# A change to a kernel

A Trainium2 kernel in Tile for eight cores. Each change is traced through the code before it is run; then its result is given, and at the end why.

## The inputs

From the reference program:

~~~python
kernel_name = 'mk_seq_postln_d1_jaxref_r8_846206'
~~~

The reference program's inputs, by name, type and shape, before any split over the cores:

~~~text
L0_attn_X: bfloat16 [2, 1024, 256]
L0_attn_ln_g: bfloat16 [256]
L0_attn_ln_b: bfloat16 [256]
L0_attn_Wq: bfloat16 [256, 256]
L0_attn_bq: bfloat16 [256]
L0_attn_Wk: bfloat16 [256, 256]
L0_attn_bk: bfloat16 [256]
L0_attn_Wv: bfloat16 [256, 256]
L0_attn_bv: bfloat16 [256]
L0_attn_Wo: bfloat16 [256, 256]
L0_attn_bo: bfloat16 [256]
L0_ffn_U: bfloat16 [8, 256, 64]
L0_ffn_V: bfloat16 [8, 64, 256]
L0_ffn_W1: bfloat16 [256, 256]
L0_ffn_b1: bfloat16 [256]
L0_ffn_W2: bfloat16 [256, 8]
L0_ffn_b2: bfloat16 [8]
~~~

## The kernel

This version passes the check below.

~~~python
import concourse.bass as bass
import concourse.tile as tile
from concourse import mybir
F32 = mybir.dt.float32
BF16 = mybir.dt.bfloat16
I32 = mybir.dt.int32
ALU = mybir.AluOpType
ACTF = mybir.ActivationFunctionType
AX = mybir.AxisListType
SHIFT = 28.0
NEG = -1.0e30
def input_shard_spec():
    return {"L0_attn_X": ("core_a", None, None)}
def kernel(tc, ins, outs):
    nc = tc.nc
    X = ins["L0_attn_X"]
    out = outs[0]
    with tc.sbuf_pool(name="cst", bufs=1) as cst, tc.sbuf_pool(name="wk", bufs=2) as wk, \
            tc.sbuf_pool(name="pp", bufs=4) as pp, \
            tc.psum_pool(name="ps_s", bufs=2) as ps_s, tc.psum_pool(name="ps_m", bufs=2) as ps_m, \
            tc.psum_pool(name="ps_a", bufs=2) as ps_a, \
            tc.manual_schedule(engines={mybir.EngineType.PE, mybir.EngineType.Pool}):
        def T(shape, dt, name):
            return cst.tile(shape, dt, name=name)
        x2 = X[0, :, :]
        xT = [T([128, 2, 512], BF16, "xT%d" % n) for n in range(2)]
        xr = [T([128, 4, 256], BF16, "xr%d" % n) for n in range(2)]
        xo = T([128, 2, 1, 256], BF16, "xo")
        wq = T([128, 2, 256], BF16, "wq")
        wkk = T([128, 2, 256], BF16, "wkk")
        wv = T([128, 2, 256], BF16, "wv")
        wo = T([128, 2, 256], BF16, "wo")
        w1 = T([128, 2, 256], BF16, "w1")
        w2 = T([128, 2, 8], BF16, "w2")
        u_sb = T([128, 2, 8, 64], BF16, "u_sb")
        vT = T([128, 2, 512], BF16, "vT")
        g = T([128, 2], BF16, "g")
        b = T([128, 2], BF16, "b")
        bq = T([128, 2], BF16, "bq")
        bv = T([128, 2], BF16, "bv")
        b1 = T([128, 2], BF16, "b1")
        bo = T([1, 256], BF16, "bo")
        b2 = T([1, 8], BF16, "b2")
        def wap(n):
            return ins[n].rearrange("(t p) e -> p t e", p=128)
        def vap(n):
            return ins[n].rearrange("(t p) -> p t", p=128)
        def xr_load(n):
            nc.scalar.dma_start(out=xr[n][:], in_=x2[512 * n:512 * (n + 1), :].rearrange("(t p) d -> p t d", p=128))
        nc.gpsimd.dma_start(out=g[:], in_=vap("L0_attn_ln_g"))
        xr_load(0)
        nc.sync.dma_start(out=wkk[:], in_=wap("L0_attn_Wk"))
        nc.sync.dma_start_transpose(out=xT[0][:], in_=x2[0:512, :])
        nc.scalar.dma_start(out=wq[:], in_=wap("L0_attn_Wq"))
        nc.scalar.dma_start(out=wv[:], in_=wap("L0_attn_Wv"))
        nc.scalar.preload_act_table_set("natural_log_exp_and_others")
        onesb = T([128, 128], BF16, "onesb")
        ident = T([128, 128], BF16, "ident")
        cen = T([128, 2, 128], BF16, "cen")
        negt = T([128, 132], BF16, "negt")
        Lw = T([128, 132], BF16, "Lw")
        L = T([128, 128], BF16, "L")
        pidx = T([128, 1], I32, "pidx")
        m_eo = T([128, 2], F32, "m_eo")
        eps = T([128, 1], F32, "eps")
        ones48 = T([128, 48], BF16, "ones48")
        vp = T([128, 8, 8, 48], BF16, "vp")
        gf = T([128, 2], F32, "gf")
        gd = T([128, 2], BF16, "gd")
        gq = T([128, 2, 256], BF16, "gq")
        gv = T([128, 2, 256], BF16, "gv")
        nc.vector.memset(onesb[:], 1.0)
        nc.vector.memset(cen[:, 1, :], -1.0 / 256)
        nc.vector.memset(eps[:], 1e-5)
        nc.vector.memset(ones48[:], 1.0)
        nc.vector.memset(ones48[:, 16:32], 0.0)
        nc.gpsimd.iota(pidx[:], pattern=[[0, 1]], base=0, channel_multiplier=1)
        nc.gpsimd.affine_select(out=ident[:], in_=onesb[:], pattern=[[-1, 128]], compare_op=ALU.is_equal,
                                fill=0.0, base=0, channel_multiplier=1)
        nc.gpsimd.dma_start(out=b[:], in_=vap("L0_attn_ln_b"))
        nc.gpsimd.dma_start(out=bq[:], in_=vap("L0_attn_bq"))
        nc.gpsimd.tensor_scalar(out=cen[:, 0, :], in0=ident[:], scalar1=-1.0 / 256, scalar2=None, op0=ALU.add)
        nc.gpsimd.memset(negt[:], NEG)
        for r in range(4):
            nc.gpsimd.affine_select(out=Lw[32 * r:32 * r + 32, :], in_=negt[32 * r:32 * r + 32, :], pattern=[[1, 132]],
                                    compare_op=ALU.is_gt, fill=0.0, base=-3, channel_multiplier=-4)
        nc.gpsimd.memset(vp[:, 0:4, :, 16:32], 0.0)
        nc.gpsimd.dma_start(out=bv[:], in_=vap("L0_attn_bv"))
        nc.gpsimd.dma_start(out=b1[:], in_=vap("L0_ffn_b1"))
        nc.gpsimd.memset(vp[:, 4:8, :, 16:32], 0.0)
        nc.gpsimd.dma_start(out=bo[:], in_=ins["L0_attn_bo"][:].unsqueeze(0))
        nc.gpsimd.dma_start(out=w2[:], in_=wap("L0_ffn_W2"))
        nc.gpsimd.dma_start(out=b2[:], in_=ins["L0_ffn_b2"][:].unsqueeze(0))
        b1f = T([128, 2], F32, "b1f")
        nc.gpsimd.tensor_copy(out=b1f[:], in_=b1[:])
        xr_load(1)
        nc.sync.dma_start_transpose(out=xT[1][:], in_=x2[512:1024, :])
        nc.sync.dma_start(out=wo[:], in_=wap("L0_attn_Wo"))
        pid_sp = nc.sync.partition_id()
        c_sp = pid_sp % 4
        nc.sync.dma_start(
            out=xo[:],
            in_=x2.rearrange("(h p c) d -> p h c d", h=2, c=4)[:, :, bass.ds(c_sp, 1), :],
        )
        for t in range(2):
            nc.sync.dma_start(out=u_sb[:, t, :, :], in_=ins["L0_ffn_U"].rearrange("k (t p) r -> t p k r", p=128)[t])
        nc.sync.dma_start(out=w1[:], in_=wap("L0_ffn_W1"))
        nc.sync.dma_start_transpose(out=vT[:], in_=ins["L0_ffn_V"].rearrange("k r d -> (k r) d"))
        st = T([128, 8, 6], F32, "st")
        mv = T([128, 8, 2], F32, "mv")
        rk = T([128, 8], F32, "rk")
        rhi = T([128, 8], BF16, "rhi")
        rlo = T([128, 8], BF16, "rlo")
        lnv = T([128, 8], F32, "lnv")
        def stats_dve(ts):
            for t in ts:
                nc.vector.bn_stats(out=st[:, t, :], in_=xr[t // 4][:, t % 4, :])
            for t in ts:
                nc.vector.bn_aggr(out=mv[:, t, :], in_=st[:, t, :])
        def stats_act(n):
            s = slice(4 * n, 4 * n + 4)
            nc.scalar.activation(out=lnv[:, s], in_=mv[:, s, 1], func=ACTF.Ln, bias=eps[:, 0:1])
            nc.scalar.activation(out=rk[:, s], in_=lnv[:, s], func=ACTF.Exp, scale=-0.5)
        def split(n):
            s = slice(4 * n, 4 * n + 4)
            nc.vector.tensor_copy(out=rhi[:, s], in_=rk[:, s])
            nc.vector.tensor_tensor(out=rlo[:, s], in0=rk[:, s], in1=rhi[:, s], op=ALU.subtract)
        def stile():
            return ps_s.tile([128, 2, 512], F32, name="s")
        def mtile(shape, dt=F32):
            return ps_m.tile(shape, dt, name="m")
        def atile():
            return ps_a.tile([128, 512], F32, name="acc")
        ck = T([128, 2, 256], BF16, "ck")
        cq = T([128, 2, 256], BF16, "cq")
        cv = T([128, 2, 256], BF16, "cv")
        kT = T([128, 2, 1024], BF16, "kT")
        qm = T([128, 2, 2, 256], BF16, "qm")
        cqv = T([128, 2], F32, "cqv")
        pbv = T([128, 2], F32, "pbv")
        cvb = T([128, 2], BF16, "cvb")
        def rB(n, p):
            for i in range(2):
                for t in range(4):
                    nc.tensor.matmul(p[:, 128 * t:128 * (t + 1)],
                                     lhsT=(rhi, rlo)[i][:, 4 * n + t:4 * n + t + 1].broadcast_to([128, 128]), rhs=ident[:],
                                     start=i == 0 and t == 0, stop=i == 1, skip_group_check=True)
        def kmm(n, T_, dst):
            for kt in range(2):
                nc.tensor.matmul(dst, lhsT=ck[:, kt, 128 * T_:128 * (T_ + 1)], rhs=xT[n][:, kt, :], start=kt == 0, stop=kt == 1)
        def qmm(h, T_, dst):
            for kt in range(2):
                nc.tensor.matmul(dst, lhsT=cq[:, kt, 128 * T_:128 * (T_ + 1)],
                                 rhs=xT[h][:, kt, :].rearrange("p (i c) -> p c i", c=4)[:, bass.ds(c_pe, 1), :],
                                 start=kt == 0, stop=kt == 1)
        def vmm(t, dst):
            for kt in range(2):
                nc.tensor.matmul(dst, lhsT=xT[t // 4][:, kt, 128 * (t % 4):128 * (t % 4 + 1)], rhs=cv[:, kt, :],
                                 start=kt == 0, stop=kt == 1)
        def vevac(t, src, eng):
            dst = vp[:, t, :, :].rearrange("p a (e x) -> p a e x", x=16)[:, :, 0:3:2, :]
            src = src.rearrange("p (a e d) -> p a e d", e=2, d=16)
            if eng is nc.scalar:
                nc.scalar.mul(out=dst, in_=src, mul=rk[:, t:t + 1])
            else:
                eng.tensor_scalar(out=dst, in0=src, scalar1=rk[:, t:t + 1], scalar2=None, op0=ALU.mult)
        def qevac(h, q, rbs):
            qt = wk.tile([128, 2, 128], F32, name="qt")
            qb = wk.tile([128, 2, 128], BF16, name="qb")
            rown = rbs.rearrange("p (i c) -> p c i", c=4)[:, bass.ds(c_dve, 1), :]
            nc.vector.tensor_tensor(out=qt[:], in0=q, in1=rown.broadcast_to([128, 2, 128]), op=ALU.mult)
            nc.vector.tensor_scalar(out=qb[:, 0, :], in0=qt[:, 0, :], scalar1=cqv[:, 0:1], scalar2=None, op0=ALU.add)
            if True:
                nc.vector.tensor_scalar(out=qb[:, 1, :], in0=qt[:, 1, :], scalar1=cqv[:, 1:2], scalar2=None, op0=ALU.add)
            for e in range(2):
                nc.vector.tensor_scalar(out=qm[:, :, e, 128 * h:128 * (h + 1)], in0=qb[:], scalar1=m_eo[:, e:e + 1],
                                        scalar2=None, op0=ALU.mult)
        def dummy(dst, n, width=512):
            for _ in range(n):
                nc.tensor.matmul(dst[:, 0:width], lhsT=onesb[:], rhs=onesb[:, 0:1].broadcast_to([128, width]), start=True, stop=True)
        with tc.manual_schedule(engines={mybir.EngineType.DVE, mybir.EngineType.Activation}):
            sA, sB = stile(), stile()
            dummy(sA[:, 1, :], 10)
            pid_pe = nc.tensor.partition_id()
            c_pe = pid_pe % 4
            pid_dve = nc.vector.partition_id()
            c_dve = pid_dve % 4
            nc.vector.tensor_scalar(out=pidx[:], in0=pidx[:], scalar1=16, scalar2=None, op0=ALU.bitwise_and)
            nc.vector.tensor_scalar(out=m_eo[:, 0:1], in0=pidx[:], scalar1=0.0, scalar2=None, op0=ALU.is_equal)
            nc.vector.tensor_scalar(out=m_eo[:, 1:2], in0=pidx[:], scalar1=0.0, scalar2=None, op0=ALU.is_gt)
            nc.vector.tensor_copy(out=gf[:], in_=g[:])
            nc.vector.tensor_scalar(out=gd[:], in0=g[:], scalar1=1.0 / 256, scalar2=None, op0=ALU.mult)
            pc_k = atile()
            for kt in range(2):
                nc.tensor.matmul(pc_k[:, 0:256], lhsT=gd[:, kt:kt + 1].broadcast_to([128, 128]), rhs=wkk[:, kt, :],
                                 start=kt == 0, stop=kt == 1)
            dummy(sA[:, 1, :], 3)
            stats_dve(range(4))
            stats_act(0)
            def gam(dst, src):
                for t in range(2):
                    nc.vector.tensor_scalar(out=dst[:, t, :], in0=src[:, t, :], scalar1=gf[:, t:t + 1], scalar2=None, op0=ALU.mult)
            def center(dst, src, ps):
                pc = ps.rearrange("p (m e) -> p m e", m=2)
                for mt in range(2):
                    for kt in range(2):
                        nc.tensor.matmul(pc[:, mt, :], lhsT=cen[:, 0 if mt == kt else 1, :], rhs=src[:, kt, :],
                                         start=kt == 0, stop=kt == 1)
                nc.scalar.copy(out=dst[:], in_=pc)
            gam(gq, wq)
            for t in range(2):
                nc.vector.scalar_tensor_tensor(out=ck[:, t, :], in0=wkk[:, t, :], scalar=gf[:, t:t + 1], in1=pc_k[:, 0:256],
                                               op0=ALU.mult, op1=ALU.subtract)
            center(cq, gq, sA[:, 0, :])
            split(0)
            gam(gv, wv)
            kmm(0, 0, sB[:, 0, :])
            rb0, rbs0 = atile(), T([128, 512], F32, "rbs0")
            rB(0, rb0)
            nc.scalar.copy(out=rbs0[:], in_=rb0[:])
            pcv = mtile([128, 512])
            center(cv, gv, pcv[:])
            pb = mtile([128, 4])
            for i, w in enumerate((wq, wv)):
                for T_ in range(2):
                    for kt in range(2):
                        nc.tensor.matmul(pb[:, 2 * i + T_:2 * i + T_ + 1], lhsT=w[:, kt, 128 * T_:128 * (T_ + 1)], rhs=b[:, kt:kt + 1],
                                         start=kt == 0, stop=kt == 1)
            pq0 = atile()
            pq0v = pq0[:, 0:256].rearrange("p (t i) -> p t i", t=2)
            for T_ in range(2):
                qmm(0, T_, pq0v[:, T_:T_ + 1, :])
            nc.vector.tensor_copy(out=L[:].unsqueeze(1), in_=Lw[:, bass.ds(3 - c_dve, 128)].unsqueeze(1))
            nc.vector.tensor_tensor(out=cqv[:], in0=pb[:, 0:2], in1=bq[:], op=ALU.add)
            nc.vector.tensor_copy(out=pbv[:], in_=pb[:, 2:4])
            nc.vector.tensor_tensor(out=kT[:, 0, 0:512], in0=sB[:, 0, :], in1=rbs0[:], op=ALU.mult)
            qevac(0, pq0v, rbs0[:])
            pv = [mtile([128, 2, 256]), None]
            for j in range(2):
                vmm(j, pv[0][:, j, :])
            kt1 = mtile([128, 512])
            kmm(0, 1, kt1[:])
            pv[1] = atile()[:].rearrange("p (a b) -> p a b", a=2)
            for j in range(2):
                vmm(2 + j, pv[1][:, j, :])
            for t in range(2):
                vevac(t, pv[0][:, t, :], nc.scalar)
            for t in range(2):
                vevac(2 + t, pv[1][:, t, :], nc.vector)
            nc.vector.tensor_tensor(out=kT[:, 1, 0:512], in0=kt1[:], in1=rbs0[:], op=ALU.mult)
            stats_dve(range(4, 8))
        uT = T([128, 4, 256], BF16, "uT")
        rbs1 = T([128, 512], F32, "rbs1")
        pq1 = []
        def f_qmm1():
            pq1.append(mtile([128, 2, 128]))
            for T_ in range(2):
                qmm(1, T_, pq1[0][:, T_:T_ + 1, :])
        def f_rb1():
            stats_act(1)
            split(1)
            nc.vector.tensor_tensor(out=cvb[:], in0=pbv[:], in1=bv[:], op=ALU.add)
            p = mtile([128, 512])
            rB(1, p)
            nc.vector.tensor_copy(out=rbs1[:], in_=p[:])
            qevac(1, pq1[0][:], rbs1[:])
        def f_k1(T_):
            def f():
                pk = mtile([128, 512])
                kmm(1, T_, pk[:])
                nc.vector.tensor_tensor(out=kT[:, T_, 512:1024], in0=pk[:], in1=rbs1[:], op=ALU.mult)
            return f
        def f_v1(tt):
            def f():
                pv = mtile([128, 2, 256])
                for j in range(2):
                    vmm(2 * tt + j, pv[:, j, :])
                for j in range(2):
                    vevac(2 * tt + j, pv[:, j, :], nc.vector)
            return f
        def f_u(jj):
            def f():
                pu = mtile([128, 2, 256], BF16)
                for j in range(2):
                    for dt in range(2):
                        nc.tensor.transpose(pu[:, j, 128 * dt:128 * (dt + 1)],
                                            u_sb[:, dt, 4 * jj + 2 * j:4 * jj + 2 * j + 2, :].rearrange("p k r -> p (k r)"), ident[:])
                nc.vector.tensor_copy(out=uT[:, 2 * jj:2 * jj + 2, :], in_=pu[:])
            return f
        yo = [T([128, 256], BF16, "y0"), T([128, 256], BF16, "y1")]
        avs = [T([128, 2, 128], BF16, "av%d" % h) for h in range(2)]
        recs = [T([128, 2, 128], F32, "rec%d" % h) for h in range(2)]
        pairs = []
        order = [(0, T_, e, 0) for T_ in range(2) for e in range(2)]
        order += [(1, T_, e, c) for c in range(2) for T_ in range(2) for e in range(2)]
        for h, T_, e, c in order:
            segs, off = [], 0
            for t in range(4 * c, 4 * c + 4):
                c0 = 32 * (t - 4 * h) if t // 4 == h else 0
                segs.append((t, c0, 128 - c0, off))
                off += 128 - c0
            pairs.append((h, T_, e, segs, off, e == 0 and c == 0, e == 1 and c == h))
        S_t, P_t, acc_t = {}, {}, {}
        def emit_S(k, rp):
            h, T_, e, segs, width, first, last = pairs[k]
            if rp == 0:
                P_t[k] = pp.tile([128, 4, 512], BF16, name="P")
            S = stile()
            if k > 0 and rp == 0:
                dummy(S[:, 0, :], 1, 256 if width == 512 else 160)
            for (t, c0, w, off) in segs:
                diag = t // 4 == h
                for rr in range(2):
                    r = 2 * rp + rr
                    nc.tensor.matmul(S[:, rr, off:off + w], lhsT=kT[32 * r:32 * r + 32, T_, 128 * t:128 * (t + 1)],
                                     rhs=qm[32 * r:32 * r + 32, T_, e, 128 * h + c0:128 * h + c0 + w],
                                     start=True, stop=not diag, skip_group_check=True)
                if diag:
                    for rr in range(2):
                        r = 2 * rp + rr
                        nc.tensor.matmul(S[:, rr, off:off + 32], lhsT=L[32 * r:32 * r + 32, :],
                                         rhs=ident[32 * r:32 * r + 32, 32 * r:32 * r + 32], start=False, stop=True,
                                         skip_group_check=True)
            nc.scalar.activation(out=P_t[k][:, 2 * rp:2 * rp + 2, 0:width], in_=S[:, :, 0:width], func=ACTF.Exp,
                                 scale=0.25, bias=-SHIFT)
        def emit_PV(k):
            h, T_, e, segs, width, first, last = pairs[k]
            if first:
                acc_t[h, T_] = atile()
            acc = acc_t[h, T_]
            P = P_t[k]
            for (t, c0, w, off) in segs:
                for o in range(2):
                    for r in range(4):
                        lhsT = vp[:, t, 4 * T_ + r, 16 * e:16 * e + 32] if o == 0 else ones48[:, 16 * e:16 * e + 32]
                        nc.tensor.matmul(acc[32 * r:32 * r + 32, 128 * o + c0:128 * o + c0 + w], lhsT=lhsT, rhs=P[:, r, off:off + w],
                                         start=first and t == 0 and o == 0, stop=True, skip_group_check=True,
                                         tile_position=(0, 32 * r))
        def fin(h, T_):
            def f():
                acc = acc_t[h, T_]
                nc.vector.reciprocal(out=recs[h][:, T_, :], in_=acc[:, 128:256])
                nc.vector.tensor_tensor(out=avs[h][:, T_, :], in0=acc[:, 0:128], in1=recs[h][:, T_, :], op=ALU.mult)
            return f
        def ln(src, dst, nm, bias):
            s6 = wk.tile([128, 6], F32, name=nm + "s")
            m2 = wk.tile([128, 2], F32, name=nm + "m")
            l = wk.tile([128, 1], F32, name=nm + "l")
            r = wk.tile([128, 1], F32, name=nm + "r")
            nc.vector.bn_stats(out=s6[:], in_=src)
            nc.vector.bn_aggr(out=m2[:], in_=s6[:])
            nc.scalar.activation(out=l[:], in_=m2[:, 1:2], func=ACTF.Ln, bias=bias)
            nc.scalar.activation(out=r[:], in_=l[:], func=ACTF.Exp, scale=-0.5)
            nc.vector.tensor_scalar(out=dst, in0=src, scalar1=m2[:, 0:1], scalar2=r[:, 0:1],
                                    op0=ALU.subtract, op1=ALU.mult)
        def tail(h):
            def pm(big=False):
                if h == 1 and big:
                    return stile()[:, 0, :]
                return mtile([128, 512])[:]
            po = pm(True)[:, 0:256]
            x1 = wk.tile([128, 256], BF16, name="x1")
            x1T = wk.tile([128, 2, 128], BF16, name="x1T")
            hT = wk.tile([128, 2, 128], BF16, name="hT")
            nm = wk.tile([128, 1], F32, name="nm")
            ex = wk.tile([128, 8], BF16, name="ex")
            es = wk.tile([128, 1], F32, name="es")
            ee = wk.tile([128, 1], F32, name="ee")
            x1e = wk.tile([128, 256], BF16, name="x1e")
            vxs = wk.tile([128, 512], F32, name="vxs")
            vx = wk.tile([128, 4, 128], BF16, name="vx")
            def s0():
                nc.tensor.matmul(po, lhsT=ident[:], rhs=xo[:, h, 0, :], start=True, stop=False)
                for T_ in range(2):
                    nc.tensor.matmul(po, lhsT=cvb[:, T_:T_ + 1].broadcast_to([128, 128]), rhs=wo[:, T_, :], start=False, stop=False)
                nc.tensor.matmul(po, lhsT=onesb[0:1, :], rhs=bo[:], start=False, stop=False)
            def s1():
                for T_ in range(2):
                    nc.tensor.matmul(po, lhsT=avs[h][:, T_, :], rhs=wo[:, T_, :], start=False, stop=T_ == 1)
                ln(po, x1[:], "l1", eps[:, 0:1])
            def s2():
                pt = mtile([128, 2, 128], BF16)
                for dt in range(2):
                    nc.tensor.transpose(pt[:, dt, :], x1[:, 128 * dt:128 * (dt + 1)], ident[:])
                nc.vector.tensor_copy(out=x1T[:], in_=pt[:])
            def s3():
                ph = [pm(True)[:, 0:128], pm()[:, 0:128]]
                for mt in range(2):
                    for kt in range(2):
                        nc.tensor.matmul(ph[mt], lhsT=w1[:, kt, 128 * mt:128 * (mt + 1)], rhs=x1T[:, kt, :],
                                         start=kt == 0, stop=kt == 1)
                    if h == 1 and mt == 1:
                        nc.scalar.activation(out=hT[:, mt, :], in_=ph[mt], func=ACTF.Relu, bias=b1f[:, mt:mt + 1])
                    else:
                        nc.vector.tensor_scalar(out=hT[:, mt, :], in0=ph[mt], scalar1=b1f[:, mt:mt + 1], scalar2=0.0,
                                                op0=ALU.add, op1=ALU.max)
            def s4():
                pl = mtile([128, 8])
                nc.tensor.matmul(pl[:], lhsT=onesb[0:1, :], rhs=b2[:], start=True, stop=False)
                for mt in range(2):
                    nc.tensor.matmul(pl[:], lhsT=hT[:, mt, :], rhs=w2[:, mt, :], start=False, stop=mt == 1)
                pvx = pm(True)
                for j in range(4):
                    for kt in range(2):
                        nc.tensor.matmul(pvx[:, 128 * j:128 * (j + 1)], lhsT=vT[:, kt, 128 * j:128 * (j + 1)], rhs=x1T[:, kt, :],
                                         start=kt == 0, stop=kt == 1)
                nc.vector.tensor_reduce(out=nm[:], in_=pl[:], axis=AX.X, op=ALU.max, negate=True)
                nc.scalar.activation(out=ex[:], in_=pl[:], func=ACTF.Exp, bias=nm[:])
                if h == 0:
                    nc.vector.tensor_copy(out=vxs[:], in_=pvx)
                else:
                    nc.scalar.copy(out=vxs[:], in_=pvx)
                nc.vector.tensor_reduce(out=es[:], in_=ex[:], axis=AX.X, op=ALU.add)
                nc.vector.tensor_scalar(out=x1e[:], in0=x1[:], scalar1=es[:], scalar2=None, op0=ALU.mult)
                nc.vector.scalar_tensor_tensor(out=ee[:], in0=es[:], scalar=1e-5, in1=es[:], op0=ALU.mult, op1=ALU.mult)
            peb = []
            def s5():
                p = mtile([128, 512])
                peb.append(p)
                for k in range(8):
                    nc.tensor.matmul(p[64 * (k % 2):64 * (k % 2) + 64, 128 * (k // 2):128 * (k // 2 + 1)],
                                     lhsT=ex[:, k:k + 1].broadcast_to([128, 64]),
                                     rhs=ident[:], start=True, stop=True, skip_group_check=True)
                for jj in range(2):
                    nc.vector.tensor_tensor(out=vx[:, 2 * jj:2 * jj + 2, :].rearrange("p a b -> p (a b)"),
                                            in0=p[:, 256 * jj:256 * (jj + 1)], in1=vxs[:, 256 * jj:256 * (jj + 1)], op=ALU.mult)
            def s6():
                pf = pm(True)[:, 0:256]
                nc.tensor.matmul(pf, lhsT=ident[:], rhs=x1e[:], start=True, stop=False)
                for j in range(4):
                    nc.tensor.matmul(pf, lhsT=vx[:, j, :], rhs=uT[:, j, :], start=False, stop=j == 3)
                ln(pf, yo[h][:], "l2", ee[:, 0:1])
            return [s0, s1, s2, s3, s4, s5, s6]
        tails = {}
        def start_tail(h, n):
            def f():
                tails[h] = tail(h)
                for i in range(n):
                    tails[h][i]()
            return f
        def st_(h, i):
            return lambda: tails[h][i]()
        def f_dummy(n, width=512):
            def f():
                d = mtile([128, 512])
                dummy(d, n, width)
            return f
        fillA = {}
        fillB = {0: [f_qmm1], 1: [f_rb1], 3: [fin(0, 0)], 4: [f_k1(0)], 5: [f_v1(2), fin(0, 1)], 6: [f_v1(3), start_tail(0, 2)],
                 7: [f_k1(1), f_u(0)], 8: [f_u(1), st_(0, 2)], 9: [fin(1, 0), st_(0, 3)], 10: [st_(0, 4)], 11: [fin(1, 1), st_(0, 5)]}
        N = len(pairs)
        emit_S(0, 0)
        emit_S(0, 1)
        for k in range(N):
            if k + 1 < N:
                emit_S(k + 1, 0)
            for f in fillA.get(k, []):
                f()
            if k + 1 < N:
                emit_S(k + 1, 1)
            if k == N - 1:
                start_tail(1, 1)()
            emit_PV(k)
            for f in fillB.get(k, []):
                f()
        tails[0][6]()
        tails[1][1]()
        for i in range(2, 7):
            tails[1][i]()
        ev = [T([128, 8, 256], BF16, "ev0"), T([128, 8, 256], BF16, "ev1")]
        with tc.collective(replica_groups=[list(range(8))], shared_outs=[ev[0][:], ev[1][:]], sems=2) as cc:
            for h in range(2):
                inc = cc.remote_dma_broadcast_einops(ev[h][:], yo[h][:], remote_sem=cc.sems[h], repeat="R p f -> S p R f")
                cc.wait_inc(cc.sems[h], inc, acquire=[ev[h][:]])
        for h in range(2):
            dst = out.rearrange("b (h p c) d -> h p b (c d)", h=2, p=128, c=4)[h]
            (nc.sync if h == 0 else nc.scalar).dma_start(out=dst, in_=ev[h][:].rearrange("p (b c) d -> p b (c d)", b=2))
~~~

## The check

Each version is built for the chip and then run in the instruction-level simulator with its race detector on. The run must end, and the outputs must be finite and agree with the reference within bounds. A version can fail by a data race, a semaphore race, a deadlock, NaN or inf, wrong values, a read of memory that it has not written, or a refusal by the build. The simulator fills memory that was never written with NaN and refuses most reads of bytes that still belong to an earlier tile. Tile gives a tile its slot at its first write; tiles of one tag take their slots in the order in which the code first writes them, while other ready work may be reordered; a deadlock over slots is found when the kernel is built.

## Change 1, to the kernel above

~~~diff
--- before.py
+++ after.py
@@ -8,7 +8,10 @@
 ACTF = mybir.ActivationFunctionType
 AX = mybir.AxisListType
 SHIFT = 28.0
+FB_ENGINES = (mybir.EngineType.PE, mybir.EngineType.DVE, mybir.EngineType.Activation)
 NEG = -1.0e30
+SUM_MIN, SUM_MAX = 1.0e-30, 1.0e30
+ALL_OK = 0x47000000
 def input_shard_spec():
     return {"L0_attn_X": ("core_a", None, None)}
 def kernel(tc, ins, outs):
@@ -19,7 +22,7 @@
             tc.sbuf_pool(name="pp", bufs=4) as pp, \
             tc.psum_pool(name="ps_s", bufs=2) as ps_s, tc.psum_pool(name="ps_m", bufs=2) as ps_m, \
             tc.psum_pool(name="ps_a", bufs=2) as ps_a, \
-            tc.manual_schedule(engines={mybir.EngineType.PE, mybir.EngineType.Pool}):
+            tc.manual_schedule(engines={mybir.EngineType.PE, mybir.EngineType.Pool, mybir.EngineType.DVE, mybir.EngineType.Activation}):
         def T(shape, dt, name):
             return cst.tile(shape, dt, name=name)
         x2 = X[0, :, :]
@@ -178,7 +181,7 @@
         def dummy(dst, n, width=512):
             for _ in range(n):
                 nc.tensor.matmul(dst[:, 0:width], lhsT=onesb[:], rhs=onesb[:, 0:1].broadcast_to([128, width]), start=True, stop=True)
-        with tc.manual_schedule(engines={mybir.EngineType.DVE, mybir.EngineType.Activation}):
+        if True:
             sA, sB = stile(), stile()
             dummy(sA[:, 1, :], 10)
             pid_pe = nc.tensor.partition_id()
@@ -308,6 +311,8 @@
             S = stile()
             if k > 0 and rp == 0:
                 dummy(S[:, 0, :], 1, 256 if width == 512 else 160)
+                if k in (3, 4):
+                    dummy(S[:, 0, :], 2)
             for (t, c0, w, off) in segs:
                 diag = t // 4 == h
                 for rr in range(2):
@@ -353,7 +358,8 @@
             nc.scalar.activation(out=r[:], in_=l[:], func=ACTF.Exp, scale=-0.5)
             nc.vector.tensor_scalar(out=dst, in0=src, scalar1=m2[:, 0:1], scalar2=r[:, 0:1],
                                     op0=ALU.subtract, op1=ALU.mult)
-        def tail(h):
+        shares = {}
+        def tail(h, share=None):
             def pm(big=False):
                 if h == 1 and big:
                     return stile()[:, 0, :]
@@ -365,10 +371,12 @@
             nm = wk.tile([128, 1], F32, name="nm")
             ex = wk.tile([128, 8], BF16, name="ex")
             es = wk.tile([128, 1], F32, name="es")
-            ee = wk.tile([128, 1], F32, name="ee")
-            x1e = wk.tile([128, 256], BF16, name="x1e")
             vxs = wk.tile([128, 512], F32, name="vxs")
-            vx = wk.tile([128, 4, 128], BF16, name="vx")
+            if share is None:
+                share = (wk.tile([128, 1], F32, name="ee"), wk.tile([128, 256], BF16, name="x1e"),
+                         wk.tile([128, 4, 128], BF16, name="vx"))
+            ee, x1e, vx = share
+            shares[h] = share
             def s0():
                 nc.tensor.matmul(po, lhsT=ident[:], rhs=xo[:, h, 0, :], start=True, stop=False)
                 for T_ in range(2):
@@ -431,6 +439,67 @@
                     nc.tensor.matmul(pf, lhsT=vx[:, j, :], rhs=uT[:, j, :], start=False, stop=j == 3)
                 ln(pf, yo[h][:], "l2", ee[:, 0:1])
             return [s0, s1, s2, s3, s4, s5, s6]
+        ok = [T([128, 2, 128], BF16, "ok%d" % h) for h in range(2)]
+        okn = [T([1, 1], F32, "okn%d" % h) for h in range(2)]
+        flag = {}
+        def guard(h, T_):
+            def f():
+                a = wk.tile([128, 128], F32, name="ga")
+                c = wk.tile([128, 128], F32, name="gc")
+                rec = recs[h][:, T_, :]
+                nc.gpsimd.tensor_scalar(out=a[:], in0=rec, scalar1=1.0 / SUM_MAX, scalar2=None, op0=ALU.is_ge)
+                nc.gpsimd.tensor_scalar(out=c[:], in0=rec, scalar1=1.0 / SUM_MIN, scalar2=None, op0=ALU.is_le)
+                nc.gpsimd.tensor_tensor(out=ok[h][:, T_, :], in0=a[:], in1=c[:], op=ALU.mult)
+            return f
+        def guard_sum(h):
+            def f():
+                p = mtile([1, 256])
+                nc.tensor.matmul(p[:], lhsT=onesb[:, 0:1], rhs=ok[h][:].rearrange("p a b -> p (a b)"), start=True, stop=True)
+                nc.vector.tensor_reduce(out=okn[h][:], in_=p[:], axis=AX.X, op=ALU.add)
+                flag[h] = nc.values_load(okn[h][:].bitcast(I32), engines=FB_ENGINES, min_val=0, max_val=ALL_OK,
+                                         skip_runtime_bounds_check_because="the count of a 0/1 tile lies in its bounds")
+            return f
+        xnm, xsm, xP, xPT = T([128, 1], F32, "xnm"), T([128, 1], F32, "xsm"), T([128, 2, 512], BF16, "xP"), T([128, 4, 128], BF16, "xPT")
+        zr, mk = T([128, 256], BF16, "zr"), T([128, 4, 128], BF16, "mk")
+        def exact(h):
+            nc.vector.memset(zr[:, 0:128], 1.0)
+            nc.vector.memset(zr[:, 128:256], 0.0)
+            for t in range(4):
+                p = mtile([128, 512])
+                nc.tensor.matmul(p[:, 0:128], lhsT=ident[32 * t:32 * t + 32, :], rhs=L[32 * t:32 * t + 32, :], start=True, stop=False)
+                nc.tensor.matmul(p[:, 0:128], lhsT=zr[32 * t:32 * t + 1, 128 - 32 * t:256 - 32 * t], rhs=negt[32 * t:32 * t + 1, 0:128],
+                                 start=False, stop=True)
+                nc.vector.tensor_copy(out=mk[:, t, :], in_=p[:, 0:128])
+            acc = atile()
+            for T_ in range(2):
+                for r in range(4):
+                    R = slice(32 * r, 32 * r + 32)
+                    for e in range(2):
+                        S = stile() if h else mtile([128, 1, 512])
+                        for c in range(h + 1):
+                            nc.tensor.matmul(S[:, c, :], lhsT=qm[R, T_, e, 128 * h:128 * h + 128], rhs=kT[R, T_, 512 * c:512 * c + 512],
+                                             start=True, stop=c < h)
+                        nc.tensor.matmul(S[:, h, :], lhsT=ident[:], rhs=mk[:].rearrange("p a b -> p (a b)"), start=False, stop=True)
+                        nm, sm, P, PT = xnm, xsm, xP, xPT
+                        nc.vector.tensor_reduce(out=nm[:], in_=S[:, 0:h + 1, :].rearrange("p a b -> p (a b)"), axis=AX.X, op=ALU.max,
+                                                negate=True)
+                        nc.vector.tensor_scalar(out=nm[:], in0=nm[:], scalar1=0.25, scalar2=None, op0=ALU.mult)
+                        for c in range(h + 1):
+                            nc.scalar.activation(out=P[:, c, :], in_=S[:, c, :], func=ACTF.Exp, scale=0.25, bias=nm[:])
+                        Pf = P[:, 0:h + 1, :].rearrange("p a b -> p (a b)")
+                        nc.vector.tensor_reduce(out=sm[:], in_=Pf, axis=AX.X, op=ALU.add)
+                        nc.vector.reciprocal(out=sm[:], in_=sm[:])
+                        nc.vector.tensor_scalar(out=Pf, in0=Pf, scalar1=sm[:], scalar2=None, op0=ALU.mult)
+                        for c in range(h + 1):
+                            pt = mtile([128, 4, 128], BF16)
+                            for j in range(4):
+                                nc.tensor.transpose(pt[:, j, :], P[:, c, 128 * j:128 * (j + 1)], ident[:])
+                            nc.vector.tensor_copy(out=PT[:], in_=pt[:])
+                            for j in range(4):
+                                nc.tensor.matmul(acc[R, 0:128], lhsT=vp[:, 4 * c + j, 4 * T_ + r, 16 * e:16 * e + 32], rhs=PT[:, j, :],
+                                                 start=e == 0 and c == 0 and j == 0, stop=e == 1 and c == h and j == 3,
+                                                 skip_group_check=True, tile_position=(0, 32 * r))
+                nc.vector.tensor_copy(out=avs[h][:, T_, :], in_=acc[:, 0:128])
         tails = {}
         def start_tail(h, n):
             def f():
@@ -445,28 +514,37 @@
                 d = mtile([128, 512])
                 dummy(d, n, width)
             return f
-        fillA = {}
-        fillB = {0: [f_qmm1], 1: [f_rb1], 3: [fin(0, 0)], 4: [f_k1(0)], 5: [f_v1(2), fin(0, 1)], 6: [f_v1(3), start_tail(0, 2)],
-                 7: [f_k1(1), f_u(0)], 8: [f_u(1), st_(0, 2)], 9: [fin(1, 0), st_(0, 3)], 10: [st_(0, 4)], 11: [fin(1, 1), st_(0, 5)]}
+        def fallback(h, n):
+            with tc.If(flag[h] < ALL_OK, preferred_fallthrough_block=False):
+                exact(h)
+                ts = tail(h, shares[h])
+                for i in range(n):
+                    ts[i]()
+        fill = {0: [f_qmm1], 2: [f_rb1], 3: [f_k1(0), fin(0, 0), guard(0, 0)], 4: [f_k1(1), fin(0, 1), guard(0, 1)],
+                5: [start_tail(0, 2), guard_sum(0)], 6: [f_v1(2), st_(0, 2)], 7: [f_v1(3), st_(0, 3)],
+                8: [f_u(0), f_u(1), st_(0, 4)], 9: [fin(1, 0), guard(1, 0), st_(0, 5)], 10: [st_(0, 6)],
+                11: [fin(1, 1), guard(1, 1)]}
         N = len(pairs)
         emit_S(0, 0)
         emit_S(0, 1)
         for k in range(N):
             if k + 1 < N:
                 emit_S(k + 1, 0)
-            for f in fillA.get(k, []):
-                f()
-            if k + 1 < N:
                 emit_S(k + 1, 1)
-            if k == N - 1:
+            else:
+                fallback(0, 7)
                 start_tail(1, 1)()
             emit_PV(k)
-            for f in fillB.get(k, []):
+            for f in fill.get(k, []):
                 f()
-        tails[0][6]()
         tails[1][1]()
-        for i in range(2, 7):
-            tails[1][i]()
+        tails[1][2]()
+        tails[1][3]()
+        guard_sum(1)()
+        tails[1][4]()
+        tails[1][5]()
+        fallback(1, 6)
+        tails[1][6]()
         ev = [T([128, 8, 256], BF16, "ev0"), T([128, 8, 256], BF16, "ev1")]
         with tc.collective(replica_groups=[list(range(8))], shared_outs=[ev[0][:], ev[1][:]], sems=2) as cc:
             for h in range(2):
~~~

### Trace

1. Hunks, in order.
   - Constants `FB_ENGINES`, `SUM_MIN`, `SUM_MAX`, `ALL_OK`.
   - The outer `manual_schedule` gains DVE and Activation; the inner one becomes `if True:`.
   - `emit_S`: two more dummies into `S[:, 0, :]` for k = 3 and 4.
   - `tail` takes `share` (ee, x1e, vx).
   - New `ok`, `okn`, `guard`, `guard_sum`, `exact`, with tags ga and gc, more m, s and acc tiles, and constants xP, xPT, zr, mk.
   - New `fallback` under `tc.If`; `fillA` and `fillB` become one reordered `fill`; the end of the kernel is reordered.

2. Constants. The guard tile holds 0 or 1 over 128 x 256 elements. If all pass, the ones-matmul gives 128 in each of 256 columns, and the reduce gives 32768.0 = 2^15. The exponent field is 127 + 15 = 142 = 0x8E, so the bits are 0x8E << 23 = 0x47000000. That equals `ALL_OK`. Any smaller nonnegative count has smaller bits, so `flag[h] < ALL_OK` is right as an integer test. 128 and 32768 are exact in fp32.

3. Full manual order. Could program order on DVE or ACT now wait in a cycle? The first part was already manual on both engines. The leading memsets precede their readers; ACT issues `xr_load(0)`, wq, wv, the preload and `xr_load(1)`, none of which waits on later work. The loop needs its own walk, in steps 4 to 7.

4. Producers against the reordered fill. Pairs 0-3 are h=0; 4-7 are h=1, c=0; 8-11 are h=1, c=1.
   - `emit_S(4, 0)` runs in trip 3 and reads `qm` columns 128-255. `f_rb1` in fill[2] calls `qevac(1, ...)`, so they are written earlier in program order.
   - `emit_S(8, 0)` runs in trip 7 and reads `kT[:, 0, 512:1024]`; `emit_S(10, 0)` in trip 9 reads T_=1. `f_k1(0)` and `f_k1(1)` are in fill[3] and fill[4], after `rbs1` exists.
   - `emit_PV(8)` reads `vp` tiles 4-7; `f_v1(2)` and `f_v1(3)` are in fill[6] and fill[7].
   - `uT` is written in fill[8] and read by s6 in fill[10]. `cvb` comes from fill[2] and s0 reads it in fill[5].
   Every moved reader keeps its writer ahead.

5. The acc tag, two slots. Order: pc_k(0), rb0(1), pq0(0), pv[1](1), acc00(0), acc01(1), acc10(0), acc11(1).
   - acc10 is first written in PV(4), and `fin(0, 0)` in fill[3] has read acc00. PV(1) finished that sum.
   - acc11 is first written in PV(6), after `fin(0, 1)` in fill[4].
   - `exact(0)` asks for the next acc in trip 11, while acc11 is still open until `fin(1, 1)`. It takes slot 0, whose acc10 was finished by PV(9) and read by `fin(1, 0)` in fill[9]. One acc tile is requested for both T_ values, so a second slot is not needed.
   - `exact(1)` takes a free slot after `fin(1, 1)`.
   No slot deadlock here.

6. The m tag, two slots. pq1 is held from fill[0] to fill[2]; only `p` of `f_rb1` comes in between, so both slots are used and no third is asked for before `qevac` reads pq1. In fill[5], `po` and then guard_sum's `p`: the next, `f_v1(2)`, needs `po` released by `ln`, whose DVE and ACT instructions come earlier in their streams. s3 takes two (`ph`) and s4 two (`pl`, `pvx`), each read before the next pair. In `exact(0)`, S is an m tile, read by the max and the Exp; pt is the other; the next S takes the first's slot. The tail in the If finds no open outer m tile: `st_(0, 6)` has read pf, and h=1 has not started.

7. The register load. Could `values_load` stall PE, DVE and ACT into a cycle? PE issues guard_sum's matmul before its load; DVE issues the reduce before its own; the ACT instructions that DVE's `ln` waits on precede ACT's load; Pool's guard needs only `recs`, written by `fin`. The chain is Pool, PE, DVE, then three loads, with no edge back. For h=1 the load comes after s3, whose ACT Relu also precedes it. The stall costs time only.

8. Guard operands. Pool reads `recs` and writes `a`, `c`, `ok`, all SBUF; the PSUM page bars GpSimd from PSUM, and none is touched. `fin(h, T_)` precedes `guard(h, T_)` at every call. Both T_ halves of `ok[h]` are written: fill[3] and [4] before fill[5]; fill[9] and [11] before `guard_sum(1)`. p is [1, 256] fp32, 1 KiB, with start set.

9. Extra dummies. `dummy(S[:, 0, :], 2)` writes 512 columns with start; each later score matmul starts with `start=True` and overwrites its columns. The diagonal add follows its own start in the same columns, so clearing by another segment comes either before or after the finished sum. The Trainium skill's PSUM page says clearing removes bits, not data. No values change.

10. Shared tail tiles. `tail(h, shares[h])` reuses ee, x1e, vx, so `tails[1][6]` reads whichever s5 ran last; fallback(1, 6) reruns s0 to s5. For h=0 seven stages run, rewriting `yo[0]`. The tags ee, x1e and vx have one tile per h, two slots. x1, x1T, ex and the others rotate tail0, fallback0, tail1, fallback1; each earlier tile has had its last reader. tail(1)'s `po`, allocated before the last PV, is an s tile after all score tiles; `exact(0)` uses no s tile.

11. Legality of `exact`, built even if skipped. zr slices are 128-32t to 256-32t: 128:256 at t=0, 96:224 at t=1, 32:160 at t=3, inside 256. lhsT and rhs start on the same partition 0, 32, 64 or 96, which the TensorE page allows. The zeros and ones give rows below 32t the NEG value, as a causal mask needs. S for h=0 is [128, 1, 512], one bank; for h=1 two banks with one matmul each. The K=128 mask matmul follows K=32 ones in one bank, but it spans every row group, including theirs. `xP[:, 0:h+1]` is written before the sum and `mk` is full after t=3. Output dtypes for sums are F32.

12. If body engines. `exact` and the tail use only tensor, vector and scalar, exactly `FB_ENGINES`, so no engine without the flag runs in it. How the builder treats `tc.If` in a manual schedule, or `preferred_fallthrough_block`, is not printed; the Trainium skill does not say.

13. Values. When sums lie within 1e-30 and 1e30 the body is skipped and results are those of the same arithmetic in another order of issue. If it ran, it computes a max-subtracted softmax into `avs`, the same quantity. Added SBUF is about 8 KiB per partition beside small constants.

14. Weighing: no fault is found. The riskiest new access is exact(0)'s acc tile while acc11 is open; `fin(1, 0)` in fill[9] closes it. The remaining risk is the builder's handling of the If and its register. The forecast is a pass.

Verdict before the run: it passes the check (chance of passing: 77 in 100).

### Result

The version passed the check.

## Why change 1 passed

A near version deadlocked:

~~~text
concourse.bass_interp.DeadlockException: Deadlock detected!
Tile s_1335 (needed by I-1313, BassTileConditionalBlock from kernel.py::519) is waiting for a slot of tag 's' (without tag= or offset=, a tile's tag is its name) of pool 'ps_s' (bufs=2); only 1 of that tag's slots is held (by s_1233), but this control-flow block can't start until as many are free as its body uses.
If the tiles on a line above must be live at the same time, raise bufs= for their tag or give some of them another tag.
Core 0, ins I-1786, InstMatmult from kernel.py::385 deadlocked waiting for instruction I-1313, BassTileConditionalBlock from kernel.py::519 to start in instruction I-1786
[cut]
~~~

From that version to this one (the hunks that bear on the fault; 5 others are left out):

~~~diff
--- before.py
+++ after.py
@@ -458,28 +460,26 @@
                                          skip_runtime_bounds_check_because="the count of a 0/1 tile lies in its bounds")
             return f
+        xnm, xsm, xP, xPT = T([128, 1], F32, "xnm"), T([128, 1], F32, "xsm"), T([128, 2, 512], BF16, "xP"), T([128, 4, 128], BF16, "xPT")
+        zr, mk = T([128, 256], BF16, "zr"), T([128, 4, 128], BF16, "mk")
         def exact(h):
-            zr = wk.tile([128, 256], BF16, name="zr")
-            mk = wk.tile([128, 4, 128], BF16, name="mk")
             nc.vector.memset(zr[:, 0:128], 1.0)
             nc.vector.memset(zr[:, 128:256], 0.0)
             for t in range(4):
-                p = atile() if t % 2 else mtile([128, 512])
+                p = mtile([128, 512])
                 nc.tensor.matmul(p[:, 0:128], lhsT=ident[32 * t:32 * t + 32, :], rhs=L[32 * t:32 * t + 32, :], start=True, stop=False)
                 nc.tensor.matmul(p[:, 0:128], lhsT=zr[32 * t:32 * t + 1, 128 - 32 * t:256 - 32 * t], rhs=negt[32 * t:32 * t + 1, 0:128],
                                  start=False, stop=True)
                 nc.vector.tensor_copy(out=mk[:, t, :], in_=p[:, 0:128])
+            acc = atile()
             for T_ in range(2):
-                acc = atile()
                 for r in range(4):
                     R = slice(32 * r, 32 * r + 32)
                     for e in range(2):
-                        S = stile()
+                        S = stile() if h else mtile([128, 1, 512])
                         for c in range(h + 1):
                             nc.tensor.matmul(S[:, c, :], lhsT=qm[R, T_, e, 128 * h:128 * h + 128], rhs=kT[R, T_, 512 * c:512 * c + 512],
                                              start=True, stop=c < h)
                         nc.tensor.matmul(S[:, h, :], lhsT=ident[:], rhs=mk[:].rearrange("p a b -> p (a b)"), start=False, stop=True)
-                        nm = wk.tile([128, 1], F32, name="xnm")
-                        sm = wk.tile([128, 1], F32, name="xsm")
-                        P = pp.tile([128, 4, 512], BF16, name="P")
+                        nm, sm, P, PT = xnm, xsm, xP, xPT
                         nc.vector.tensor_reduce(out=nm[:], in_=S[:, 0:h + 1, :].rearrange("p a b -> p (a b)"), axis=AX.X, op=ALU.max,
                                                 negate=True)
@@ -531,15 +531,11 @@
             if k + 1 < N:
                 emit_S(k + 1, 0)
-            for f in fillA.get(k, []):
-                f()
-            if k + 1 < N:
                 emit_S(k + 1, 1)
-            if k == N - 1:
+            else:
+                fallback(0, 7)
                 start_tail(1, 1)()
             emit_PV(k)
-            for f in fillB.get(k, []):
+            for f in fill.get(k, []):
                 f()
-        tails[0][6]()
-        fallback(0, 7)
         tails[1][1]()
         tails[1][2]()
~~~

The easiest place to break is slot space around `tc.If`. The message gives the rule: the block "can't start until as many are free as its body uses", so no body tile may count on a slot that an outer tile still holds.

In the near version `start_tail(1, 1)` ran in the last trip, and `fallback(0, 7)` came after the loop. `po` for h=1 is an s tile, held until `tails[1][1]()` later. `exact(0)` took `S = stile()` many times. One of two s slots was held (s_1233, likely that `po`), the block lacked a free slot, and the matmul I-1786 (likely s1's use of `po`) waited for the block.

Here `fallback(0, 7)` stands before `start_tail(1, 1)()`, and `S = stile() if h else mtile([128, 1, 512])` leaves its body without s tiles.

The earlier place puts the block before `emit_PV(11)`, when acc11 and the last P tile are live. A single `acc = atile()` outside the T_ loop and `p = mtile([128, 512])` need one acc slot; the constant `xP` needs none of `pp`. `fallback(1, 6)` starts after the tail's s tiles `po`, `ph[0]` and `pvx` have been read; `pf` of s6 is first written after the block. The simulator run passed; a chip was not run.

The trace in hindsight. The forecast was right. Steps 5, 6 and 10 decided it: one acc slot suffices, no outer m tile is open, and "`exact(0)` uses no s tile". They argued by slot order; the rule that the block waits for all its slots comes from the message.

Step 11 has one false statement: "two banks with one matmul each". For h=1, bank 0 gets one matmul, but bank 1 gets two, the score and the mask, in one started group; the conclusion stands.

The P pool was not checked: P of pair 11 is live across the block, and `xP` settles it. Step 12 left the builder's handling of `tc.If` unread; this result settles that it builds here. Whether the fallback body's arithmetic ran at all is not shown.

To carry over. When a conditional block's body takes pool tiles, count for each tag the slots that its new tiles use and the outer tiles still live at the block's place; the slots for its new tiles must all be free at its start.
